# A change to a kernel

A Trainium2 kernel in raw Bass. Each change is traced through the code before it is run; then its result is given, and at the end why.

## The inputs

From the reference program:

~~~python
kernel_name = 'mk_flamingo_gated_d4_seqx_r8_5fb62d'
~~~

The reference program's inputs, by name, type and shape:

~~~text
x: float32 [4, 256, 256]
itok_BxS_13_99985: int32 [4, 256]
ctx_2048: float32 [4, 256, 256]
mask_Bx1xSxS_fk0: float32 [4, 1, 256, 256]
g_xattn: float32 [4]
g_ffn: float32 [4]
L0_ffn_gate_w: float32 [32, 256]
L0_ffn_Wg: float32 [32, 256, 96]
L0_ffn_Wu: float32 [32, 256, 96]
L0_ffn_Wd: float32 [32, 96, 256]
L0_ffn_cWg: float32 [16, 256, 128]
L0_ffn_cWu: float32 [16, 256, 128]
L0_ffn_cWd: float32 [16, 128, 256]
L1_xattn_Wq: float32 [256, 256]
L1_xattn_bq: float32 [256]
L1_xattn_Wkv: float32 [256, 512]
L1_xattn_bkv: float32 [512]
L1_xattn_Wp: float32 [256, 256]
L1_xattn_bp: float32 [256]
L1_ffn_gate_weight: float32 [128, 256]
L1_ffn_gate_up_proj: float32 [48, 192, 256]
L1_ffn_down_proj: float32 [48, 256, 96]
L1_ffn_old_to_new: int32 [128]
L2_xattn_Wq: float32 [256, 256]
L2_xattn_Wk: float32 [256, 256]
L2_xattn_Wv: float32 [256, 256]
L2_xattn_Wo: float32 [256, 256]
L2_xattn_gate: float32 [1, 32, 1, 1]
L2_ffn_gate_w: float32 [2, 256]
L2_ffn_w_gate: float32 [2, 1024, 256]
L2_ffn_w_up: float32 [2, 1024, 256]
L2_ffn_w_down: float32 [2, 256, 1024]
L3_ffn_w_gate: float32 [256, 8]
L3_ffn_w_gate_up: float32 [8, 256, 256]
L3_ffn_w_down: float32 [8, 128, 256]
L3_ffn_w_sh_gate_up: float32 [256, 1024]
L3_ffn_w_sh_down: float32 [512, 256]
~~~

## The kernel

This version passes the check below. Parts that the changes do not touch are left out, as marked.

~~~python
from contextlib import ExitStack
import numpy as np
import concourse.bass as bass
from concourse import mybir
F32 = mybir.dt.float32
F16 = mybir.dt.float16
I16 = mybir.dt.int16
I32 = mybir.dt.int32
ALU = mybir.AluOpType
ACT = mybir.ActivationFunctionType
AX = mybir.AxisListType
RMAX = bass.bass_isa.ReduceOp.max
P = 128
D = 256
KT = D // P
B, S = 4, 256
T = B * S
NT = T // P
HALF = 512
LAYERS = 8
# ... lines 21 to 26 stand in the diff
XT_ORDER = [0, 1, 2, 3, 4, 5, 7]
ROUTER = {1: (0, 32, 4), 3: (32, 128, 8), 5: (160, 2, 1), 7: (162, 8, 2)}
# ... lines 29 to 35 left out
CS = 256.0
HS = 16.0
GS = 256.0
# ... lines 39 to 47 stand in the diff
EPS = 1e-5
FP8_MAX = 448.0
HPG = 4
L2_HEADS, L2_DIM = 16, 16
L2_GROUPS = L2_HEADS // HPG
L2_UNITS = HPG * NT
L4_HEADS, L4_DIM = 32, 8
L4_GROUPS = L4_HEADS // HPG
L4_UNITS = HPG * B
AW_COLS = {"l2q": 0, "l2k": 256, "l2v": 512, "l2p": 768, "l4q": 1024, "l4k": 1280, "l4v": 1536, "l4o": 1792}
AWN = 2048
def build(nc, w_blocks, w_router, w_attn, x_in, ctxt, tok_ids, mask, g_all, l2_bias_rows, l2_bias_v,
          l4_gate, o2n_col, o2n_row, k_sel, k_rope, k_ident, k_ident16, k_tri, k_iota, out):
    ctx = ExitStack()
    with ctx:
        def sb(name, shape, dt=F32):
            return ctx.enter_context(nc.sbuf_tensor(name, shape, dt))
        def sem(name):
            return ctx.enter_context(nc.semaphore(name))
        s2_all = ctx.enter_context(nc.psum_tensor("s2_all", [P, 4, 512], F32))
        bank = [s2_all[:, i, :] for i in range(4)]
        s2 = [s2_all[:, 2 * i:2 * i + 2, :].rearrange("p a k -> p (a k)") for i in range(2)]
        bank += [ctx.enter_context(nc.psum_tensor(f"bank{i}", [P, 512], F32)) for i in range(4, 8)]
        bank16 = [b[:, :].bitcast(F16) for b in bank]
# ... lines 72 to 74 left out
        xt_hi = sb("xt_hi", [P, KT, T], F16)
        xt_lo = sb("xt_lo", [P, KT, T], F16)
# ... lines 77 to 80 left out
        rw_hi = sb("rw_hi", [P, KT, ROUTER_COLS], F16)
        rw_lo = sb("rw_lo", [P, KT, ROUTER_COLS], F16)
# ... lines 83 to 89 stand in the diff
        gated = ffbuf[:, T:2 * T].rearrange("p (s c) -> p s c", s=2)
        hid = ffbuf[:, 2 * T:3 * T].rearrange("p (s c) -> p s c", s=2)
# ... lines 92 to 94 left out
        ident16 = sb("ident16", [P, P], F16)
# ... lines 96 to 100 left out
        moments = sb("moments", [P, NT, 2])
        std = sb("std", [P, NT])
# ... lines 103 to 109 stand in the diff
        ids = sb("ids", [P, NT])
        id_ge = sb("id_ge", [P, 3, NT])
        small = sb("small", [P, 8, P])
        region = sb("region", [P, 6 * NT * D])
        R = NT * D
# ... lines 115 to 144 left out
        qn = region[:, 0:R].rearrange("p (t d) -> p t d", t=NT)
        kn = region[:, R:2 * R].rearrange("p (t d) -> p t d", t=NT)
        akn = region[:, 2 * R:3 * R].rearrange("p (t d) -> p t d", t=NT)
        tmp = region[:, 3 * R:4 * R].rearrange("p (t d) -> p t d", t=NT)
# ... lines 149 to 177 stand in the diff
        s_const = sem("s_const")
        s_map = sem("s_map")
# ... lines 180 to 200 left out
        s_gated = sem("s_gated")
# ... lines 202 to 207 stand in the diff
        s_ws = sem("s_ws")
# ... lines 209 to 227 left out
        a4_e = sem("a4_e")
        a4_ed = sem("a4_ed")
# ... lines 230 to 238 left out
        f6_wq = sem("f6_wq")
# ... lines 240 to 249 stand in the diff
                sp.dma_start(w_in[:, j, :], w_blocks[n]).then_inc(w_land[j], 16)
            sp.dma_start(x[:, :, :], x_in).then_inc(s_const, 16)
            sp.dma_start(ctxf, ctxt).then_inc(s_const, 16)
            sp.dma_start(ident[:, :], k_ident).then_inc(s_const, 16)
            sp.dma_start(ident16[:, :], k_ident16).then_inc(s_const, 16)
            sp.dma_start(bias_rows[:, :, :].rearrange("p a d -> p (a d)"), l2_bias_rows.partition_broadcast(P)
                         ).then_inc(s_const, 16)
            sp.dma_start(bias_v[:, :], l2_bias_v).then_inc(s_const, 16)
            sp.dma_start(rope[:, :, :, :], k_rope).then_inc(s_const, 16)
            sp.dma_start(gate4[:, :], l4_gate.partition_broadcast(P)).then_inc(s_const, 16)
            sp.dma_start(g_raw[:, :], g_all.partition_broadcast(P)).then_inc(s_const, 16)
# ... lines 261 to 267 stand in the diff
            with sp.Fori(1, RUN_BLOCKS // RING) as it:
                for j in range(RING):
                    sp.wait_ge(w_split, it * RING + (j + 1 - RING))
                    sp.dma_start(w_in[:, j, :], w_blocks[bass.ds(it * RING + j, 1)].rearrange("a p n -> (a p) n")
                                 ).then_inc(w_land[j], 16)
            sp.wait_ge(ln_var, LAYERS + 1)
# ... lines 274 to 276 left out
        def _(pool):
# ... lines 278 to 292 left out
            def ffn(l):
                first, blocks = FFN[l]
                it0, it1 = first // RING, (first + blocks) // RING
                if l == 0:
                    iteration(0, True)
# ... lines 298 to 345 stand in the diff
                if l == 2:
# ... lines 347 to 353 left out
        def _(pe):
            def mm3(outp, pairs, first=True, last=True):
                steps = [(a, c) for a, b, c, d in pairs] + [(a, d) for a, b, c, d in pairs] + \
                        [(b, c) for a, b, c, d in pairs]
                for n, (lhs, rhs) in enumerate(steps):
                    m = nc.tensor.matmul(outp, lhs, rhs, start=(first and n == 0),
                                         stop=(last and n == len(steps) - 1), skip_group_check=True)
                return m
# ... lines 362 to 373 left out
            def router(l):
                c0, ne, _ = ROUTER[l]
                for i in range(NT):
                    pairs = [(*x_tile(i)[k], rw_hi[:, k, c0:c0 + ne], rw_lo[:, k, c0:c0 + ne]) for k in range(KT)]
                    m = mm3(bank[4 + i // 4][:, (i % 4) * P:(i % 4) * P + ne], pairs)
                m.then_inc(s_logit, 1)
            def transpose_weights(l):
                f = FFN_ORDER.index(l)
                pe.wait_ge(s_ws, f + 1)
# ... lines 383 to 388 stand in the diff
                for a in range(3):
# ... lines 390 to 407 left out
            def ffn(l):
                first, blocks = FFN[l]
                it0, it1 = first // RING, (first + blocks) // RING
                def gate_up(it, k, fresh):
# ... lines 412 to 416 left out
                    for a in range(2):
                        pairs = [(w_hi[:, s, (2 * a + kk) * P:(2 * a + kk + 1) * P],
# ... lines 419 to 421 left out
                        m = mm3(bank[2 * h + a][:, :], pairs)
                    m.then_inc(s_gu, 1)
# ... lines 424 to 430 stand in the diff
                def down(it, k):
                    s, h = k // 2, k % 2
                    pe.wait_ge(s_hl, it * UNITS + (k + 1))
                    for t in range(4):
                        i = 4 * h + t
                        pair = (hid_hi[:, h, t * P:(t + 1) * P], hid_lo[:, h, t * P:(t + 1) * P],
# ... lines 437 to 479 left out
            def attention2():
# ... lines 481 to 493 left out
                for i in range(NT):
                    for c in range(KT):
                        m = nc.tensor.transpose(bank16[4 + i // 4][:, (i % 4) * D + c * P:(i % 4) * D + (c + 1) * P],
                                                vint[:, c, i * P:(i + 1) * P], ident16[:, :])
                m.then_inc(a2_vtp, 1)
# ... lines 499 to 519 stand in the diff
                                             start=(k == 0), stop=(k == NT - 1), skip_group_check=True)
                    m.then_inc(G[2, "pv"], 1)
                with pe.Fori(0, L2_GROUPS) as g:
                    pe.wait_ge(G[2, "staged"], g + 1)
                    for n, st in enumerate((q_st, k_st)):
                        for i in range(NT):
                            m = nc.tensor.transpose(bank16[4 + n][:, i * P:(i + 1) * P],
                                                    st[:, i, :, :].rearrange("p h c -> p (h c)"), ident16[:, :])
# ... lines 528 to 536 stand in the diff
                    values(g, L2_UNITS - 1)
                output_projection(2, "l2p")
            def attention4():
                project(x_tile, 0, "l4q", a4_p)
                project(x_tile, 4, "l4k", a4_p)
                pe.wait_ge(a4_ed, 1)
# ... lines 543 to 556 stand in the diff
                                                 q_t[r:r + 32, (2 * b + q) * P:(2 * b + q + 1) * P],
                                                 kk[r:r + 32, b * S:(b + 1) * S], start=True, stop=True,
# ... lines 559 to 604 stand in the diff
                for k in range(KT):
# ... lines 606 to 637 left out
        def _(act):
# ... lines 639 to 679 left out
            def attention2():
# ... lines 681 to 690 left out
                with act.Fori(0, L2_GROUPS) as g:
                    act.wait_ge(G[2, "tp"], g * 2 + 1)
                    nc.scalar.activation(q_t, bank16[4], ACT.Copy).then_inc(G[2, "te"], 1)
                    def evacuate(v):
                        act.wait_ge(G[2, "pt"], g * L2_UNITS + (v + 1))
                        if v >= 2:
                            act.wait_ge(G[2, "pv"], g * L2_UNITS + (v - 1))
                        nc.scalar.activation(p2_t[:, v % 2, :], bank_i16[4 + v % 2], ACT.Copy).then_inc(G[2, "ev_a"], 1)
                    for v in range(L2_UNITS):
                        h, i = v // NT, v % NT
                        act.wait_ge(G[2, "nb"], g * L2_UNITS + (v + 1))
                        if v >= 2:
                            act.wait_ge(G[2, "pt"], g * L2_UNITS + (v - 1))
# ... lines 704 to 710 stand in the diff
            def attention4():
                act.wait_ge(ln_xn, 4 * NT + 1)
                act.dma_start(mask_sb, mask).then_inc(a4_mask, 16)
                nc.scalar.activation(gate4[:, :], gate4[:, :], ACT.Tanh).then_inc(a4_gate, 1)
                def out(b0, dst, scale, n):
                    act.wait_ge(a4_p, n)
                    for b in range(4):
                        m = nc.scalar.activation(dst[:, 2 * b:2 * b + 2, :].rearrange("p t d -> p (t d)"),
# ... lines 719 to 755 stand in the diff
                act.dma_start(ctx6.rearrange("p (k t) -> p k t", k=KT), ctxt).then_inc(f6_ctx, 16)
# ... lines 757 to 760 left out
            act.wait_ge(s_const, 16 * LOADS)
            nc.scalar.activation(g_tanh[:, :], g_raw[:, :], ACT.Tanh).then_inc(s_setup_act, 1)
            nc.scalar.activation(c_hi[:, :, :], ctxf, ACT.Copy, scale=CS).then_inc(s_setup_act, 1)
            nc.scalar.activation(aw_hi[:, :, :], awf, ACT.Copy, scale=WS).then_inc(s_setup_act, 1)
# ... lines 765 to 770 stand in the diff
                    act.dma_start(o2n_c, o2n_col).then_inc(s_map, 16)
# ... lines 772 to 791 left out
        def _(dve):
            n_own = [0]
            def link(ins):
                n_own[0] += 1
                ins.then_inc(s_v, 1)
                dve.wait_ge(s_v, n_own[0])
# ... lines 798 to 949 left out
            def attention2():
# ... lines 951 to 993 left out
                with dve.Fori(0, L2_GROUPS) as g:
                    dve.wait_ge(G[2, "tp"], g * 2 + 2)
                    nc.vector.tensor_copy(k_t, bank16[5]).then_inc(G[2, "te"], 1)
                    def evacuate(v):
                        dve.wait_ge(G[2, "pt"], g * L2_UNITS + (v + 1))
                        if v >= 2:
                            dve.wait_ge(G[2, "pv"], g * L2_UNITS + (v - 1))
                        nc.vector.tensor_copy(p2_t[:, v % 2, :], bank_i16[4 + v % 2]).then_inc(G[2, "ev_v"], 1)
                    for v in range(L2_UNITS):
                        h, i = v // NT, v % NT
                        dve.wait_ge(G[2, "s"], g * L2_UNITS + (v + 1))
                        nc.vector.tensor_reduce(small[:, 0, v:v + 1], s2[v % 2], AX.X, ALU.max
                                                ).then_inc(G[2, "chain"], 1)
# ... lines 1007 to 1013 stand in the diff
                    dve.wait_ge(G[2, "chain"], g * (L2_UNITS + 1) + (L2_UNITS + 1))
                    dve.wait_ge(G[2, "pv"], g * L2_UNITS + L2_UNITS)
                    inv = small[:, 3, 0:L2_UNITS].rearrange("p (h t) -> p t h", h=HPG)
# ... lines 1017 to 1021 left out
            def attention4():
# ... lines 1023 to 1030 left out
                def rotate(y):
# ... lines 1032 to 1042 left out
                    link(m)
                    v = y.rearrange("p t (h d) -> p (t h) d", d=L4_DIM)
# ... lines 1045 to 1124 stand in the diff
                wide = [P, 16, P]
                xmax, wmax, wall = small[:, 2, 0:16], small[:, 0, 0:16], small[:, 1, 0:16]
                inv, prod = small[:, 3, 0:16], small[:, 3, 64:96]
# ... lines 1128 to 1181 left out
            for l in range(NLAYERS):
# ... lines 1183 to 1196 left out
                    attention4()
                if l == 6:
                    fp8_gemm()
            nc.vector.memset(small[:, 7, 0:1], 0.0).then_inc(ln_var, LAYERS + 1 - NLAYERS)
NLAYERS = 8
RUN_BLOCKS = max(f + n for l, (f, n) in FFN.items() if l < NLAYERS)
def selector():
    sel = np.zeros((P, BLOCKS * P), np.float16)
    def put(l, rows):
        c = FFN[l][0] * P + np.arange(len(rows))
        sel[rows, c] = 1.0
# ... lines 1208 to 1215 left out
    inv = 1.0 / 10000.0 ** (np.arange(0, L4_DIM, 2, dtype=np.float32) / L4_DIM)
# ... lines 1217 to 1220 left out
def kernel(**inputs):
# ... lines 1222 to 1230 left out
        return np.concatenate([cols(gate), cols(up), down.reshape(n, P, D)], axis=2)
# ... lines 1232 to 1278 left out
    for name, v in arrays.items():
        v = np.ascontiguousarray(v)
        feed[f"in_{name}"] = v
        args.append(nc.dram_tensor(f"in_{name}", v.shape, mybir.dt.from_np(v.dtype), kind="ExternalInput").ap())
# ... lines 1283 to 1287 left out
~~~

## The check

Each version is built for the chip and then run in the instruction-level simulator with its race detector on. The run must end, and the outputs must be finite and agree with the reference within bounds. A version can fail by a data race, a semaphore race, a deadlock, NaN or inf, wrong values, a read of memory that it has not written, or a refusal by the build. The simulator fills memory that was never written with NaN and refuses most reads of bytes that still belong to an earlier tile.

## Change 1, to the kernel above

~~~diff
--- before.py
+++ after.py
@@ -21,6 +21,7 @@
 FFN = {0: (0, 8), 1: (8, 40), 3: (48, 36), 5: (84, 16), 7: (100, 12)}
 FFN_ORDER = [0, 1, 3, 5, 7]
 BLOCKS = 112
+SEL_BLOCKS = max(n for _, n in FFN.values())
 RING = 4
 UNITS = 2 * RING
 ATTN_LAYERS = [2, 4]
@@ -39,9 +40,6 @@
 KS = 64.0
 XW = 1.0 / (XS * WS)
 CW = 1.0 / (CS * WS)
-VS = 16.0
-AVS = 1024.0
-PS = 1024.0
 MAGIC = 1.5 * 2.0 ** 23
 BIG = 3.0e38
 F32_MIN = float(np.finfo(np.float32).min)
@@ -83,7 +81,7 @@
         w_in = sb("w_in", [P, RING, 3 * D])
         w_hi = sb("w_hi", [P, RING, 3 * D], F16)
         w_lo = sb("w_lo", [P, RING, 3 * D], F16)
-        sel = sb("sel", [P, BLOCKS * P], F16)
+        sel = sb("sel", [P, SEL_BLOCKS * P], F16)
         cwt = sb("cwt", [P, T], F16)
         ffbuf = sb("ffbuf", [P, 3 * T])
         silu = ffbuf[:, 0:T].rearrange("p (s c) -> p s c", s=2)
@@ -103,7 +101,7 @@
         rstd = sb("rstd", [P, NT])
         eps = sb("eps", [P, 1])
         ws_col = sb("ws_col", [P, 1])
-        scratch = sb("scratch", [P, 2])
+        scratch = sb("scratch", [P, 3])
         weights = sb("weights", [P, NT, 64])
         wsplit = sb("wsplit", [P, NT, P], F16)
         ids_i = sb("ids_i", [P, NT], I32)
@@ -149,29 +147,29 @@
         vt = region[:, 2 * R:3 * R].rearrange("p (k t) -> p k t", k=KT)
         vint = region[:, 3 * R:3 * R + R // 2].bitcast(F16).rearrange("p (k t) -> p k t", k=KT)
         v16 = region[:, 4 * R:4 * R + R // 2].bitcast(F16).rearrange("p (t d) -> p t d", t=NT)
-        v16_lo = region[:, 4 * R + R // 2:5 * R].bitcast(F16).rearrange("p (t d) -> p t d", t=NT)
-        av16 = region[:, 5 * R:5 * R + R // 2].bitcast(F16).rearrange("p (t d) -> p t d", t=NT)
-        av16_lo = region[:, 5 * R + R // 2:6 * R].bitcast(F16).rearrange("p (t d) -> p t d", t=NT)
+        vn = region[:, 4 * R:5 * R].rearrange("p (t d) -> p t d", t=NT)
+        avn = region[:, 5 * R:6 * R].rearrange("p (t d) -> p t d", t=NT)
         on = xn
         bias_rows = sb("bias_rows", [P, 3, D])
         bias_v = sb("bias_v", [P, KT])
         rope = sb("rope", [P, 2, 2, L4_DIM])
         gate4 = sb("gate4", [P, L4_HEADS])
-        ag = sb("ag", [P, 11 * T], F16)
-        q_st = ag[:, 0:T].rearrange("p (t h c) -> p t h c", t=NT, h=HPG)
-        k_st = ag[:, T:2 * T].rearrange("p (t h c) -> p t h c", t=NT, h=HPG)
-        ak_st = ag[:, 2 * T:3 * T].rearrange("p (t h c) -> p t h c", t=NT, h=HPG)
-        q_t, k_t, ak_t = ag[:, 3 * T:4 * T], ag[:, 4 * T:5 * T], ag[:, 5 * T:6 * T]
-        v_st = ag[:, 6 * T:7 * T]
-        v2_st = v_st[:, 0:NT * 64].rearrange("p (t c) -> p t c", t=NT)
-        v4_st = v_st.rearrange("p (a t c) -> p a t c", a=4, t=NT)
-        p2 = ag[:, 7 * T:9 * T].bitcast(I16).rearrange("p (s k) -> p s k", s=2)
-        p2_f = ag[:, 7 * T:9 * T].rearrange("p (s k) -> p s k", s=2)
-        p2_t = ag[:, 9 * T:11 * T].rearrange("p (s k) -> p s k", s=2)
-        p4 = ag[:, 7 * T:11 * T].bitcast(F32).rearrange("p (s a q k) -> p s a q k", s=2, a=2, q=2)
+        ag = sb("ag", [P, 13 * T], F16)
+        staging = [[ag[:, (3 * s + n) * T:(3 * s + n + 1) * T].rearrange("p (t h c) -> p t h c", t=NT, h=HPG)
+                    for s in range(2)] for n in range(3)]
+        q_st, k_st = staging[0][0], staging[1][0]
+        q_t, k_t, ak_t = ag[:, 6 * T:7 * T], ag[:, 7 * T:8 * T], ag[:, 8 * T:9 * T]
+        v2_st = ak_t[:, 0:NT * 64].rearrange("p (t c) -> p t c", t=NT)
+        p2 = ag[:, 9 * T:11 * T].bitcast(I16).rearrange("p (s k) -> p s k", s=2)
+        p2_f = ag[:, 9 * T:11 * T].rearrange("p (s k) -> p s k", s=2)
+        p2_t = ag[:, 11 * T:13 * T].rearrange("p (s k) -> p s k", s=2)
+        p4 = ag[:, 9 * T:13 * T].bitcast(F32).rearrange("p (s a q k) -> p s a q k", s=2, a=2, q=2)
+        VC = L4_DIM + 1
+        v4_st = sb("v4_st", [P, 2, 2, NT, HPG * VC])
         mask_sb = ffbuf[:, 0:2 * T].rearrange("p (b q k) -> p b q k", b=B, q=2)
         masked = ffbuf[:, 2 * T:3 * T].rearrange("p (s q k) -> p s q k", s=2, q=2)
-        p4_hi, p4_lo = xt_hi, xt_lo
+        p4_t = [t.rearrange("p k t -> p (k t)").bitcast(F32).rearrange("p (s c) -> p s c", s=2)
+                for t in (xt_hi[:, :, :], xt_lo[:, :, :])]
         scales = small[:, 4:6, :].rearrange("p a (t h) -> p a t h", t=NT)
         scale_g = small[:, 6, 0:2 * NT * HPG].rearrange("p (a t h) -> p a t h", a=2, t=NT)
         block = ctx.enter_context(nc.Block())
@@ -202,6 +200,7 @@
         s_hid = sem("s_hid")
         s_hh = sem("s_hh")
         s_hl = sem("s_hl")
+        s_sel = sem("s_sel")
         s_logit = sem("s_logit")
         s_rexp_in = sem("s_rexp_in")
         s_rexp = sem("s_rexp")
@@ -240,10 +239,14 @@
         f6_mm = sem("f6_mm")
         G = {}
         for l in ATTN_LAYERS:
-            for name in ("staged", "pool", "tp", "te", "s", "nb", "exp", "pt", "ev_a", "ev_v", "pv", "free", "chain",
+            for name in ("staged", "pool", "tp", "te", "te_v", "s", "nb", "exp", "pt", "ev_a", "ev_v", "pv", "free", "chain",
                          "ot", "oh", "ol", "y"):
                 G[l, name] = sem(f"g{l}_{name}")
-        LOADS = 16
+        def evacuated2(g, v):
+            if v % 4 == 3:
+                return G[2, "ev_a"], g * (L2_UNITS // 4) + (v // 4 + 1)
+            return G[2, "ev_v"], g * (L2_UNITS // 4 * 3) + (v // 4 * 3 + v % 4 + 1)
+        LOADS = 15
         @block.sync
         def _(sp):
             def weight_block(n, j):
@@ -261,7 +264,6 @@
             sp.dma_start(ids_i[:, :], tok_ids).then_inc(s_const, 16)
             for j in range(RING):
                 weight_block(j, j)
-            sp.dma_start(sel[:, :], k_sel).then_inc(s_const, 16)
             sp.dma_start(rwf, w_router).then_inc(s_const, 16)
             for k in range(4):
                 sp.dma_start(awf[:, :, k * 512:(k + 1) * 512], w_attn[:, :, k * 512:(k + 1) * 512]).then_inc(s_const, 16)
@@ -298,48 +300,59 @@
                     it0 = 1
                 with pool.Fori(it0, it1) as it:
                     iteration(it, False)
-            def carry_wait():
-                nc.gpsimd.tensor_tensor(scratch[:, 0:1], ws_col[:, :], ws_col[:, :], ALU.mult)
+            def carry_wait(c):
+                nc.gpsimd.tensor_tensor(scratch[:, c:c + 1], ws_col[:, :], ws_col[:, :], ALU.mult)
             def attention2():
                 pool.wait_ge(a2_ready, 1)
                 pool.wait_ge(a2_v16, 1)
-                nc.gpsimd.memset(scratch[:, 1:2], 0.0).then_inc(G[2, "free"], 1)
+                nc.gpsimd.memset(scratch[:, 2:3], 0.0).then_inc(G[2, "free"], 1)
                 with pool.Fori(0, L2_GROUPS) as g:
                     c = bass.ds(g * 64, 64)
                     qv = qn[:, :, c].rearrange("p t (h d) -> p t h d", h=HPG)
                     kv = kn[:, :, c].rearrange("p t (h d) -> p t h d", h=HPG)
                     pool.wait_ge(G[2, "free"], g + 1)
-                    carry_wait()
+                    carry_wait(0)
                     nc.gpsimd.tensor_copy(q_st[:, :, :, 0:16], qv)
                     nc.gpsimd.tensor_copy(q_st[:, :, :, 16:32], qv)
                     nc.gpsimd.tensor_copy(k_st[:, :, :, 0:16], kv).then_inc(G[2, "pool"], 1)
                     nc.gpsimd.tensor_copy(v2_st, v16[:, :, c])
                     nc.gpsimd.tensor_copy(scale_g, scales[:, :, :, bass.ds(g * HPG, HPG)])
                     pool.wait_ge(G[2, "pool"], g + 1)
-                    carry_wait()
+                    carry_wait(1)
                     nc.gpsimd.tensor_tensor(k_st[:, :, :, 16:32], kv, k_st[:, :, :, 0:16], ALU.subtract
                                             ).then_inc(G[2, "staged"], 1)
             def attention4():
                 pool.wait_ge(a4_ready, 1)
-                nc.gpsimd.memset(scratch[:, 1:2], 0.0).then_inc(G[4, "free"], 1)
-                with pool.Fori(0, L4_GROUPS) as g:
+                nc.gpsimd.memset(v4_st[:, :, :, :, :].rearrange("p s a t c -> p (s a t c)"), 1.0).then_inc(G[4, "free"], 1)
+                pool.wait_ge(G[4, "free"], 1)
+                def stage(g, s, peeled):
                     c = bass.ds(g * 32, 32)
-                    pool.wait_ge(G[4, "free"], g + 1)
-                    carry_wait()
-                    st = [(q_st, qn, (0, 8), (16, 24)), (k_st, kn, (0, 16), (8, 24)), (ak_st, akn, (0, 16), (8, 24))]
+                    if not peeled:
+                        pool.wait_ge(G[4, "tp"], g * 3 - 3)
+                        pool.wait_ge(G[4, "pv"], g * L4_UNITS - L4_UNITS)
+                        carry_wait(0)
+                    st = [(staging[0][s], qn, (0, 8), (16, 24)), (staging[1][s], kn, (0, 16), (8, 24)),
+                          (staging[2][s], akn, (0, 16), (8, 24))]
                     for dst, src, hi, lo in st:
                         v = src[:, :, c].rearrange("p t (h d) -> p t h d", h=HPG)
                         for o_ in hi:
                             nc.gpsimd.tensor_copy(dst[:, :, :, o_:o_ + 8], v).then_inc(G[4, "pool"], 1)
-                    for a_, src in enumerate((v16, v16_lo, av16, av16_lo)):
-                        nc.gpsimd.tensor_copy(v4_st[:, a_, :, :], src[:, :, c])
                     pool.wait_ge(G[4, "pool"], g * 6 + 6)
-                    carry_wait()
+                    carry_wait(1)
                     for dst, src, hi, lo in st:
                         v = src[:, :, c].rearrange("p t (h d) -> p t h d", h=HPG)
                         for o_ in lo:
-                            nc.gpsimd.tensor_tensor(dst[:, :, :, o_:o_ + 8], v, dst[:, :, :, 0:8], ALU.subtract
-                                                    ).then_inc(G[4, "staged"], 1)
+                            nc.gpsimd.tensor_tensor(dst[:, :, :, o_:o_ + 8], v, dst[:, :, :, 0:8], ALU.subtract)
+                    for a_, src in enumerate((vn, avn)):
+                        m = nc.gpsimd.tensor_copy(
+                            v4_st[:, s, a_, :, :].rearrange("p t (h c) -> p t h c", h=HPG)[:, :, :, 0:L4_DIM],
+                            src[:, :, c].rearrange("p t (h d) -> p t h d", h=HPG))
+                    m.then_inc(G[4, "staged"], 1)
+                for s in range(2):
+                    stage(s, s, True)
+                with pool.Fori(1, L4_GROUPS // 2) as pair:
+                    for s in range(2):
+                        stage(pair * 2 + s, s, False)
             for l in range(NLAYERS):
                 if l in FFN:
                     ffn(l)
@@ -383,6 +396,7 @@
                 for i in range(NT):
                     m = nc.tensor.transpose(bank16[6][:, i * P:(i + 1) * P], wsplit[:, i, :], ident16[:, :])
                 m.then_inc(s_cwt_ps, 1)
+                pe.wait_ge(s_sel, 16 * (f + 1))
                 pe.wait_ge(s_cwt, f + 1)
             def map_experts():
                 pe.wait_ge(m_old, 1)
@@ -424,7 +438,7 @@
                 def combine(it, k):
                     h = k % 2
                     pe.wait_ge(s_silu, it * UNITS + (k + 1))
-                    c = it * (RING * P) + (k // 2) * P
+                    c = it * (RING * P) + (k // 2 - first) * P
                     w = sel[:, c:c + P] if isinstance(c, int) else sel[:, bass.ds(c, P)]
                     nc.tensor.matmul(bank[2 * h][:, :], w, cwt[:, h * HALF:(h + 1) * HALF],
                                      start=True, stop=True, skip_group_check=True).then_inc(s_cw, 1)
@@ -499,21 +513,20 @@
                 pe.wait_ge(a2_v16, 1)
                 def scores(g, v):
                     r, i = 32 * (v // NT), v % NT
-                    if v >= 2:
-                        pe.wait_ge(G[2, "exp"], g * L2_UNITS + (v - 1))
                     for h in range(2):
                         m = nc.tensor.matmul(bank[2 * (v % 2) + h][:, :], q_t[r:r + 32, i * P:(i + 1) * P],
                                              k_t[r:r + 32, h * HALF:(h + 1) * HALF], start=True, stop=True)
                     m.then_inc(G[2, "s"], 1)
                 def turn(g, v):
-                    pe.wait_ge(G[2, "exp"], g * L2_UNITS + (v + 1))
+                    if v >= 2:
+                        pe.wait_ge(*evacuated2(g, v - 2))
                     for k in range(NT):
                         m = nc.tensor.transpose(bank16[4 + v % 2][:, k * P:(k + 1) * P],
                                                 p2_f[:, v % 2, k * P:(k + 1) * P], ident16[:, :])
                     m.then_inc(G[2, "pt"], 1)
                 def values(g, v):
                     h, i = v // NT, v % NT
-                    pe.wait_ge(G[2, "ev_a" if v % 2 else "ev_v"], g * (L2_UNITS // 2) + (v // 2 + 1))
+                    pe.wait_ge(*evacuated2(g, v))
                     for k in range(NT):
                         m = nc.tensor.matmul(bank[6][:, i * 64 + h * 16:i * 64 + (h + 1) * 16],
                                              p2_t[:, v % 2, k * P:(k + 1) * P], v2_st[:, k, h * 16:(h + 1) * 16],
@@ -528,9 +541,11 @@
                         m.then_inc(G[2, "tp"], 1)
                     pe.wait_ge(G[2, "te"], g * 2 + 2)
                     scores(g, 0)
+                    scores(g, 1)
                     for v in range(L2_UNITS):
-                        if v + 1 < L2_UNITS:
-                            scores(g, v + 1)
+                        pe.wait_ge(G[2, "exp"], g * L2_UNITS + (v + 1))
+                        if v + 2 < L2_UNITS:
+                            scores(g, v + 2)
                         turn(g, v)
                         if v:
                             values(g, v - 1)
@@ -543,14 +558,11 @@
                 project(x_tile, 0, "l4v", a4_p)
                 pe.wait_ge(a4_e, 1)
                 project(c_tile, 4, "l4k", a4_p)
-                pe.wait_ge(a4_ed, 2)
+                pe.wait_ge(a4_e, 2)
                 project(c_tile, 0, "l4v", a4_p)
                 def scores(g, u):
                     b, h = u // HPG, u % HPG
                     r = 32 * h
-                    if u >= 2:
-                        pe.wait_ge(G[4, "exp"], g * L4_UNITS + (u - 1))
-                        pe.wait_ge(G[4, "nb"], g * L4_UNITS + (u - 1))
                     for a_, kk in enumerate((k_t, ak_t)):
                         for q in range(2):
                             m = nc.tensor.matmul(bank[2 * (u % 2) + a_][:, q * S:(q + 1) * S],
@@ -559,46 +571,52 @@
                                                  skip_group_check=True)
                     m.then_inc(G[4, "s"], 1)
                 def turn(g, u):
-                    pe.wait_ge(G[4, "exp"], g * L4_UNITS + (u + 1))
-                    if u:
-                        pe.wait_ge(G[4, "ev_v"], g * L4_UNITS + u)
                     for a_ in range(2):
+                        if u:
+                            pe.wait_ge(G[4, ("ev_a", "ev_v")[a_]], g * L4_UNITS + u)
                         for k in range(2):
                             for q in range(2):
                                 m = nc.tensor.transpose(bank[4 + a_][:, k * S + q * P:k * S + (q + 1) * P],
                                                         p4[:, u % 2, a_, q, k * P:(k + 1) * P], ident[:, :])
-                    m.then_inc(G[4, "pt"], 1)
-                def values(g, u):
+                        m.then_inc(G[4, "pt"], 1)
+                def values(g, u, s):
                     b, h = u // HPG, u % HPG
-                    pe.wait_ge(G[4, "ev_v"], g * L4_UNITS + (u + 1))
                     for a_ in range(2):
+                        pe.wait_ge(G[4, ("ev_a", "ev_v")[a_]], g * L4_UNITS + (u + 1))
                         for q in range(2):
-                            o_ = bank[6][:, a_ * D + (2 * b + q) * 32 + h * 8:a_ * D + (2 * b + q) * 32 + h * 8 + 8]
-                            pairs = []
+                            c = (2 * b + q) * HPG * VC + h * VC
                             for k in range(2):
-                                c = slice(a_ * HALF + k * S + q * P, a_ * HALF + k * S + (q + 1) * P)
-                                pairs.append((p4_hi[:, u % 2, c], p4_lo[:, u % 2, c],
-                                              v4_st[:, 2 * a_, 2 * b + k, h * 8:h * 8 + 8],
-                                              v4_st[:, 2 * a_ + 1, 2 * b + k, h * 8:h * 8 + 8]))
-                            m = mm3(o_, pairs)
+                                m = nc.tensor.matmul(bank[6 + a_][:, c:c + VC],
+                                                     p4_t[a_][:, u % 2, k * S + q * P:k * S + (q + 1) * P],
+                                                     v4_st[:, s, a_, 2 * b + k, h * VC:(h + 1) * VC],
+                                                     start=(k == 0), stop=(k == 1), skip_group_check=True)
                     m.then_inc(G[4, "pv"], 1)
-                with pe.Fori(0, L4_GROUPS) as g:
-                    pe.wait_ge(G[4, "staged"], g * 6 + 6)
-                    for n, st in enumerate((q_st, k_st, ak_st)):
-                        bb = (4, 5, 7)[n]
-                        for i in range(NT):
-                            m = nc.tensor.transpose(bank16[bb][:, i * P:(i + 1) * P],
-                                                    st[:, i, :, :].rearrange("p h c -> p (h c)"), ident16[:, :])
-                        m.then_inc(G[4, "tp"], 1)
-                    pe.wait_ge(G[4, "te"], g * 3 + 3)
-                    scores(g, 0)
-                    for u in range(L4_UNITS):
-                        if u + 1 < L4_UNITS:
-                            scores(g, u + 1)
-                        turn(g, u)
-                        if u:
-                            values(g, u - 1)
-                    values(g, L4_UNITS - 1)
+                with pe.Fori(0, L4_GROUPS // 2) as pair:
+                    for s in range(2):
+                        g = pair * 2 + s
+                        pe.wait_ge(G[4, "staged"], g + 1)
+                        for n in range(3):
+                            if n == 2:
+                                pe.wait_ge(G[4, "te"], g * 2 + 1)
+                            for i in range(NT):
+                                m = nc.tensor.transpose(bank16[(4, 5, 4)[n]][:, i * P:(i + 1) * P],
+                                                        staging[n][s][:, i, :, :].rearrange("p h c -> p (h c)"),
+                                                        ident16[:, :])
+                            m.then_inc(G[4, "tp"], 1)
+                        pe.wait_ge(G[4, "te"], g * 2 + 2)
+                        pe.wait_ge(G[4, "te_v"], g + 1)
+                        scores(g, 0)
+                        scores(g, 1)
+                        for u in range(L4_UNITS):
+                            pe.wait_ge(G[4, "exp"], g * L4_UNITS + (u + 1))
+                            if u + 2 < L4_UNITS:
+                                scores(g, u + 2)
+                            turn(g, u)
+                            if u == 1:
+                                pe.wait_ge(G[4, "free"], g + 1)
+                            if u:
+                                values(g, u - 1, s)
+                        values(g, L4_UNITS - 1, s)
                 output_projection(4, "l4o")
             def fp8_gemm():
                 pe.wait_ge(f6_xq, 1)
@@ -704,7 +722,7 @@
                         nc.scalar.activation(p2[:, v % 2, :], s2[v % 2], ACT.Exp, bias=small[:, 1, v:v + 1],
                                              scale=scale_g[:, 0, i, h:h + 1], accum_out=small[:, 2, v:v + 1]
                                              ).then_inc(G[2, "exp"], 1)
-                        if v and v % 2 == 0:
+                        if v % 4 == 0 and v:
                             evacuate(v - 1)
                     evacuate(L2_UNITS - 1)
                 output_projection(2)
@@ -719,37 +737,38 @@
                                                  bank[b0 + b][:, :], ACT.Copy, scale=scale)
                     m.then_inc(a4_e, 1)
                 out(4, kn, XW, 2)
-                out(0, v16, XW * VS, 3)
+                out(0, vn, XW, 3)
                 out(4, akn, CW * KS, 4)
-                out(0, av16, CW * AVS, 5)
-                with act.Fori(0, L4_GROUPS) as g:
-                    act.wait_ge(G[4, "tp"], g * 3 + 1)
-                    nc.scalar.activation(q_t, bank16[4], ACT.Copy).then_inc(G[4, "te"], 1)
-                    act.wait_ge(G[4, "tp"], g * 3 + 3)
-                    nc.scalar.activation(ak_t, bank16[7], ACT.Copy).then_inc(G[4, "te"], 1)
-                    def evacuate(u):
-                        act.wait_ge(G[4, "pt"], g * L4_UNITS + (u + 1))
-                        if u >= 2:
-                            act.wait_ge(G[4, "pv"], g * L4_UNITS + (u - 1))
-                        for a_ in range(2):
-                            m = nc.scalar.activation(p4_hi[:, u % 2, a_ * HALF:(a_ + 1) * HALF], bank[4 + a_][:, :],
-                                                     ACT.Copy)
-                        m.then_inc(G[4, "ev_a"], 1)
-                    for u in range(L4_UNITS):
-                        act.wait_ge(G[4, "nb"], g * L4_UNITS + (u + 1))
-                        if u >= 2:
-                            act.wait_ge(G[4, "pt"], g * L4_UNITS + (u - 1))
-                        for a_ in range(2):
-                            for q in range(2):
-                                c = a_ * 32 + 2 * u + q
-                                src = masked[:, u % 2, q, :] if a_ == 0 else bank[2 * (u % 2) + 1][:, q * S:(q + 1) * S]
-                                m = nc.scalar.activation(p4[:, u % 2, a_, q, :], src, ACT.Exp,
-                                                         bias=small[:, 1, c:c + 1], scale=1.0 if a_ == 0 else 1.0 / KS,
-                                                         accum_out=small[:, 2, c:c + 1])
-                        m.then_inc(G[4, "exp"], 1)
-                        if u:
-                            evacuate(u - 1)
-                    evacuate(L4_UNITS - 1)
+                out(0, avn, CW, 5)
+                with act.Fori(0, L4_GROUPS // 2) as pair:
+                    for s in range(2):
+                        g = pair * 2 + s
+                        act.wait_ge(G[4, "tp"], g * 3 + 1)
+                        nc.scalar.activation(q_t, bank16[4], ACT.Copy).then_inc(G[4, "te"], 1)
+                        act.wait_ge(G[4, "tp"], g * 3 + 3)
+                        nc.scalar.activation(ak_t, bank16[4], ACT.Copy).then_inc(G[4, "te"], 1)
+                        def evacuate(u):
+                            act.wait_ge(G[4, "pt"], g * (2 * L4_UNITS) + (2 * u + 1))
+                            if u >= 2:
+                                act.wait_ge(G[4, "pv"], g * L4_UNITS + (u - 1))
+                            nc.scalar.activation(p4_t[0][:, u % 2, :], bank[4][:, :], ACT.Copy
+                                                 ).then_inc(G[4, "ev_a"], 1)
+                        for u in range(L4_UNITS):
+                            act.wait_ge(G[4, "nb"], g * L4_UNITS + (u + 1))
+                            if u >= 2:
+                                act.wait_ge(G[4, "pt"], g * (2 * L4_UNITS) + (2 * u - 2))
+                            for a_ in range(2):
+                                for q in range(2):
+                                    c = a_ * 32 + 2 * u + q
+                                    src = (masked[:, u % 2, q, :] if a_ == 0
+                                           else bank[2 * (u % 2) + 1][:, q * S:(q + 1) * S])
+                                    m = nc.scalar.activation(p4[:, u % 2, a_, q, :], src, ACT.Exp,
+                                                             bias=small[:, 1, c:c + 1],
+                                                             scale=1.0 if a_ == 0 else 1.0 / KS)
+                            m.then_inc(G[4, "exp"], 1)
+                            if u:
+                                evacuate(u - 1)
+                        evacuate(L4_UNITS - 1)
                 output_projection(4)
             def fp8_gemm():
                 act.wait_ge(ln_xn, 6 * NT + 1)
@@ -765,6 +784,9 @@
             nc.scalar.activation(rw_hi[:, :, :], rwf, ACT.Copy, scale=WS).then_inc(s_setup_act, 1)
             for l in range(NLAYERS):
                 norm(l)
+                if l in FFN:
+                    first, blocks = FFN[l]
+                    act.dma_start(sel[:, 0:blocks * P], k_sel[:, first * P:(first + blocks) * P]).then_inc(s_sel, 16)
                 if l == 3:
                     act.wait_ge(ln_xn, 3 * NT + 1)
                     act.dma_start(o2n_r, o2n_row.partition_broadcast(P)).then_inc(s_map, 16)
@@ -1007,7 +1029,7 @@
                         dve.wait_ge(G[2, "chain"], g * (L2_UNITS + 1) + (v + 1))
                         nc.vector.tensor_scalar(small[:, 1, v:v + 1], small[:, 0, v:v + 1], scale_g[:, 1, i, h:h + 1],
                                                 float(np.log(255.0)), ALU.mult, ALU.add).then_inc(G[2, "nb"], 1)
-                        if v % 2:
+                        if v % 4:
                             evacuate(v - 1)
                     dve.wait_ge(G[2, "exp"], g * L2_UNITS + L2_UNITS)
                     nc.vector.reciprocal(small[:, 3, 0:L2_UNITS], small[:, 2, 0:L2_UNITS]).then_inc(G[2, "chain"], 1)
@@ -1045,80 +1067,64 @@
                     w = tmp.rearrange("p t (h d) -> p (t h) d", d=L4_DIM)
                     nc.vector.tensor_tensor(v[:, :, 0:4], v[:, :, 0:4], w[:, :, 0:4], ALU.subtract)
                     link(nc.vector.tensor_tensor(v[:, :, 4:8], v[:, :, 4:8], w[:, :, 4:8], ALU.add))
-                def low(b0, hi, lo, scale, n):
-                    dve.wait_ge(a4_e, n)
-                    for b in range(4):
-                        t = slice(2 * b, 2 * b + 2)
-                        m = nc.vector.scalar_tensor_tensor(out=lo[:, t, :].rearrange("p t d -> p (t d)"),
-                                                           in0=bank[b0 + b][:, :], scalar=scale,
-                                                           in1=hi[:, t, :].rearrange("p t d -> p (t d)"),
-                                                           op0=ALU.mult, op1=ALU.subtract)
-                    return m
-                low(0, v16, v16_lo, XW * VS, 2).then_inc(a4_ed, 1)
                 rotate(qn)
                 rotate(kn)
-                link(low(0, av16, av16_lo, CW * AVS, 4))
+                dve.wait_ge(a4_e, 4)
                 dve.wait_ge(a4_mask, 16)
                 link(nc.vector.tensor_scalar(mask_sb, mask_sb, F32_MIN, None, ALU.max))
                 dve.wait_ge(a4_gate, 1)
                 nc.vector.memset(small[:, 7, 0:1], 0.0).then_inc(a4_ready, 1)
-                with dve.Fori(0, L4_GROUPS) as g:
-                    def chain(ins, n):
-                        ins.then_inc(G[4, "chain"], 1)
-                        dve.wait_ge(G[4, "chain"], g * (L4_UNITS + 4) + n)
-                    dve.wait_ge(G[4, "tp"], g * 3 + 2)
-                    nc.vector.tensor_copy(k_t, bank16[5]).then_inc(G[4, "te"], 1)
-                    def evacuate(u):
-                        dve.wait_ge(G[4, "ev_a"], g * L4_UNITS + (u + 1))
-                        for a_ in range(2):
-                            c = slice(a_ * HALF, (a_ + 1) * HALF)
-                            m = nc.vector.tensor_tensor(p4_lo[:, u % 2, c], bank[4 + a_][:, :], p4_hi[:, u % 2, c],
-                                                        ALU.subtract)
-                        m.then_inc(G[4, "ev_v"], 1)
-                    for u in range(L4_UNITS):
-                        b = u // HPG
-                        dve.wait_ge(G[4, "s"], g * L4_UNITS + (u + 1))
-                        nc.vector.tensor_reduce(small[:, 0, 32 + 2 * u:32 + 2 * u + 2],
-                                                bank[2 * (u % 2) + 1][:, :].rearrange("p (q k) -> p q k", q=2),
-                                                AX.X, ALU.max)
-                        for q in range(2):
-                            m = nc.vector.tensor_tensor_reduce(out=masked[:, u % 2, q, :],
-                                                               in0=bank[2 * (u % 2)][:, q * S:(q + 1) * S],
-                                                               in1=mask_sb[:, b, q, :], scale=1.0, scalar=F32_MIN,
-                                                               op0=ALU.add, op1=ALU.max,
-                                                               accum_out=small[:, 0, 2 * u + q:2 * u + q + 1])
-                        chain(m, u + 1)
-                        nc.vector.tensor_scalar(small[:, 1, 2 * u:2 * u + 2], small[:, 0, 2 * u:2 * u + 2], -1.0,
-                                                float(np.log(PS)), ALU.mult, ALU.add)
-                        nc.vector.tensor_scalar(small[:, 1, 32 + 2 * u:32 + 2 * u + 2],
-                                                small[:, 0, 32 + 2 * u:32 + 2 * u + 2], -1.0 / KS,
-                                                float(np.log(PS)), ALU.mult, ALU.add).then_inc(G[4, "nb"], 1)
-                        if u:
-                            evacuate(u - 1)
-                    evacuate(L4_UNITS - 1)
-                    n = L4_UNITS
-                    rm, ra = small[:, 3, 0:32], small[:, 3, 32:64]
-                    t_m = tmp[:, 0:4, :].rearrange("p a d -> p (a d)")[:, 0:256]
-                    t_a = tmp[:, 4:8, :].rearrange("p a d -> p (a d)")[:, 0:256]
-                    chain(nc.vector.reciprocal(small[:, 3, 0:64], small[:, 2, 0:64]), n + 1)
-                    nc.vector.tensor_scalar(rm, rm, 1.0 / VS, None, ALU.mult)
-                    chain(nc.vector.tensor_scalar(ra, ra, 1.0 / AVS, None, ALU.mult), n + 2)
-                    ra4 = ra.rearrange("p (b h q) -> p b h q", b=B, h=HPG)
-                    gt = gate4[:, bass.ds(g * HPG, HPG)].unsqueeze(1).unsqueeze(3).broadcast_to([P, B, HPG, 2])
-                    chain(nc.vector.tensor_tensor(ra4, ra4, gt, ALU.mult), n + 3)
-                    dve.wait_ge(G[4, "pv"], g * L4_UNITS + L4_UNITS)
-                    for a_, (r_, t_) in enumerate(((rm, t_m), (ra, t_a))):
-                        for b in range(B):
-                            inv = r_[:, 8 * b:8 * b + 8].rearrange("p (h q) -> p q h", q=2)
-                            sl = slice(64 * b, 64 * b + 64)
-                            m = nc.vector.tensor_tensor(t_[:, sl].rearrange("p (q h d) -> p q h d", q=2, h=HPG),
-                                                        bank[6][:, a_ * D + 64 * b:a_ * D + 64 * b + 64]
-                                                        .rearrange("p (q h d) -> p q h d", q=2, h=HPG),
-                                                        inv.unsqueeze(3).broadcast_to([P, 2, HPG, L4_DIM]), ALU.mult)
-                    chain(m, n + 4)
-                    nc.vector.tensor_tensor(on[:, :, bass.ds(g * 32, 32)], t_m.rearrange("p (t c) -> p t c", t=NT),
-                                            t_a.rearrange("p (t c) -> p t c", t=NT), ALU.add
-                                            ).then_inc(G[4, "free"], 1)
+                with dve.Fori(0, L4_GROUPS // 2) as pair:
+                    for s in range(2):
+                        g = pair * 2 + s
+                        def chain(ins, n):
+                            ins.then_inc(G[4, "chain"], 1)
+                            dve.wait_ge(G[4, "chain"], g * (L4_UNITS + 3) + n)
+                        dve.wait_ge(G[4, "tp"], g * 3 + 2)
+                        nc.vector.tensor_copy(k_t, bank16[5]).then_inc(G[4, "te_v"], 1)
+                        def evacuate(u):
+                            dve.wait_ge(G[4, "pt"], g * (2 * L4_UNITS) + (2 * u + 2))
+                            if u >= 2:
+                                dve.wait_ge(G[4, "pv"], g * L4_UNITS + (u - 1))
+                            nc.vector.tensor_copy(p4_t[1][:, u % 2, :], bank[5][:, :]).then_inc(G[4, "ev_v"], 1)
+                        for u in range(L4_UNITS):
+                            b = u // HPG
+                            dve.wait_ge(G[4, "s"], g * L4_UNITS + (u + 1))
+                            nc.vector.tensor_reduce(small[:, 0, 32 + 2 * u:32 + 2 * u + 2],
+                                                    bank[2 * (u % 2) + 1][:, :].rearrange("p (q k) -> p q k", q=2),
+                                                    AX.X, ALU.max)
+                            for q in range(2):
+                                m = nc.vector.tensor_tensor_reduce(out=masked[:, u % 2, q, :],
+                                                                   in0=bank[2 * (u % 2)][:, q * S:(q + 1) * S],
+                                                                   in1=mask_sb[:, b, q, :], scale=1.0, scalar=F32_MIN,
+                                                                   op0=ALU.add, op1=ALU.max,
+                                                                   accum_out=small[:, 0, 2 * u + q:2 * u + q + 1])
+                            chain(m, u + 1)
+                            nc.vector.tensor_scalar(small[:, 1, 2 * u:2 * u + 2], small[:, 0, 2 * u:2 * u + 2], -1.0,
+                                                    None, ALU.mult)
+                            nc.vector.tensor_scalar(small[:, 1, 32 + 2 * u:32 + 2 * u + 2],
+                                                    small[:, 0, 32 + 2 * u:32 + 2 * u + 2], -1.0 / KS,
+                                                    None, ALU.mult).then_inc(G[4, "nb"], 1)
+                            if u:
+                                evacuate(u - 1)
+                        evacuate(L4_UNITS - 1)
+                        n = L4_UNITS
+                        o_m, o_a = (bank[6 + a_][:, 0:NT * HPG * VC].rearrange("p (t h c) -> p t h c", t=NT, h=HPG)
+                                    for a_ in range(2))
+                        rm, ra = (small[:, 3, 32 * a_:32 * a_ + 32].rearrange("p (t h) -> p t h", h=HPG)
+                                  for a_ in range(2))
+                        t_m, t_a = (tmp[:, a_, :].rearrange("p (t h d) -> p t h d", t=NT, h=HPG) for a_ in range(2))
+                        wide = [P, NT, HPG, L4_DIM]
+                        dve.wait_ge(G[4, "pv"], g * L4_UNITS + L4_UNITS)
+                        nc.vector.reciprocal(rm, o_m[:, :, :, L4_DIM])
+                        chain(nc.vector.reciprocal(ra, o_a[:, :, :, L4_DIM]), n + 1)
+                        gt = gate4[:, bass.ds(g * HPG, HPG)].unsqueeze(1).broadcast_to([P, NT, HPG])
+                        chain(nc.vector.tensor_tensor(ra, ra, gt, ALU.mult), n + 2)
+                        nc.vector.tensor_tensor(t_m, o_m[:, :, :, 0:L4_DIM], rm.unsqueeze(3).broadcast_to(wide), ALU.mult)
+                        chain(nc.vector.tensor_tensor(t_a, o_a[:, :, :, 0:L4_DIM], ra.unsqueeze(3).broadcast_to(wide),
+                                                      ALU.mult), n + 3)
+                        nc.vector.tensor_tensor(on[:, :, bass.ds(g * 32, 32)].rearrange("p t (h d) -> p t h d", h=HPG),
+                                                t_m, t_a, ALU.add).then_inc(G[4, "free"], 1)
                 output_projection(4)
             def fp8_gemm():
                 q16, e16 = (v.rearrange("p (n c) -> p n c", c=P) for v in (q6, e6))
~~~

### Trace

1. Hunks in order.
 - Constants: `SEL_BLOCKS` = 40; VS, AVS, PS go.
 - `sel` shrinks; `scratch` gets 3 columns.
 - Views: `vn`, `avn` in float32; `ag` 13T; double `staging`; `v2_st` on `ak_t`; new `v4_st`; `p4_t` over xt_hi/xt_lo.
 - Semaphores `s_sel`, `te_v`; `evacuated2`; LOADS 15.
 - SP: the sel load goes.
 - Pool: two-slot staging in layer 4.
 - PE: sel wait and index; layer 2 lookahead of two; layer 4 projection wait, scores, turn, values.
 - ACT: evacuation split, layer 4 evacuations, sel DMA.
 - DVE: evacuation split, both `low` calls removed, new layer 4 tail.

2. Loads. The s_const DMAs were x, ctxf, ident, ident16, bias_rows, bias_v, rope, gate4, g_raw (9), ids, sel, rwf and four awf: 16. Without sel there are 15, equal to LOADS.

3. Space. sel frees 72*128*2 = 18432 B. `ag` adds 4096, `v4_st` 2*2*8*36*4 = 4608, scratch 4. The total shrinks.

4. sel. Layer 1 has first = 8 and it from 2: c = 2*512 + (0-8)*128 = 0. The last block is it = 11, k//2 = 3: 5632+(3-8)*128 = 4992 = 39*128, inside 40 blocks. Layer 7: it = 25, 12800-12800 = 0. PE waits `s_sel` 16*(f+1), one DMA per FFN layer. Can the next DMA overwrite sel while combine reads? It is issued after `norm(l)` on ACT. The body of norm is left out; its data come from the previous layer's result, which follows every combine. No fault shows in the printed lines.

5. Layer 2. L2_UNITS = 32. DVE evacuates v-1 when v%4 is nonzero: 0,1,2,4,5,6,...,30, 24 per group. ACT evacuates 3,7,...,27 and then 31, 8 per group. `evacuated2` gives v=3: ev_a 8g+1; v=4: ev_v 24g+4, both matching. Before turn(v) PE waits for evacuation v-2, so bank 4+v%2 is free. scores(v+2) follows exp v, so banks 2*(v%2) and +1 have been read by ACT, and by DVE through nb. Is there a cycle at v=4? ACT evacuate(3) needs turn(3), which needs exp(3) (already issued) and DVE evacuate(1), which DVE does at its v=2. It closes. p2_t slots still wait for pv of v-2. `v2_st` takes 512 of the 1024 elements of ak_t, idle in layer 2.

6. Layer 4 Pool. The memset of v4_st precedes `free` = 1, which Pool waits for. Groups 0 and 1 are peeled; for g=2 it waits tp >= 3 and pv >= 16, so group 0 has left slot 0. The pool count is 6 per group, matching g*6+6. `staged` rises once per group and PE waits g+1. The last group, g=7, waits tp 18 and pv 96, which end group 5; correct.

7. Layer 4 PE/ACT/DVE. te is ACT only, 2 per group; te_v is DVE only. The third transpose reuses bank 4 after te 2g+1. pt rises twice per unit: ACT's evacuation of u waits 32g+2u+1, DVE's 32g+2u+2. ACT's exp of u waits 2u-2, which is turn(u-2) complete, freeing p4[u%2]. turn(u) waits ev_a and ev_v separately before banks 4 and 5. values(0) waits `free` g+1, so DVE has read banks 6 and 7 of g-1. scores(u+2) follows exp u, which follows nb u, so masked and banks 0-3 are clear. For u=15, PE's final values waits ev 16g+16, supplied by the trailing evacuations. No cycle.

8. Shapes. p4 takes 4T float16 = 2048 float32 = 2*2*2*256. p4_t is 1024 float32 as [2,512]. Outputs reach 8*36 = 288 columns of one bank. Both matmul operands are float32. Each pair with start/stop finishes before the next start; a start clears bits and not data, as the Trainium skill's PSUM page states. Column 8 of v4_st stays 1.0, so it gives the sum; scales XW, CW and 1/KS cancel. The chain count is 16+3 = 19, as in `L4_UNITS + 3`. No DVE instruction takes two PSUM tensors.

9. Projection phase. ACT calls `out(4, kn, XW, 2)` for a4_e = 1, vn for 2, akn for 3, avn for 4. PE reuses banks 0-3 for the context v after a4_e 2, so vn is out. The first a4_ed wait remains; it came before the v projection in the old kernel, so its increment belongs to the left-out q evacuation on DVE, not to the removed `low`.

10. Waits that left with `low`. The old DVE order was `low(0, v16, v16_lo, XW * VS, 2)`, whose first line is `dve.wait_ge(a4_e, 2)`, then `rotate(qn)`, `rotate(kn)`. That wait also covered kn, since a4_e = 1 marks ACT's write of kn. Now the order is `rotate(qn)`, `rotate(kn)`, and only then `dve.wait_ge(a4_e, 4)`. What orders ACT's write of kn before DVE's reading and in-place writing in `rotate(kn)`? `link` waits only on s_v, DVE's own semaphore. qn comes from a4_p 1, which says nothing about the k projection (a4_p 2) or ACT's evacuation. The engines run independently unless a semaphore stands between them, as the Trainium skill's architecture overview says. ACT can still be writing kn while DVE rotates it.

11. Could a left-out line close this? Part of `rotate` and the eight lines before it are not printed. rotate takes only y, with no count, and the old code needed no further wait there. No printed line orders the pair.

12. Remaining: Pool's reads of kn, akn, vn, avn follow a4_ready, after a4_e 4, and are safe.

13. Weighing. The loop counts, slots and shapes close. The one open place is kn between ACT's `out(4, kn, XW, 2)` and DVE's `rotate(kn)`, exposed by removing the a4_e wait. It lacks an order on every schedule, so the detector should report a data race in layer 4, unless an unprinted wait exists. The forecast is a data race.

Verdict before the run: it fails with a data race (chance of passing: 30 in 100).

### Result

The version passed the check.

## Why change 1 passed

A near version failed with a semaphore race:

~~~text
SemaphoreRace: PE (I-4152) waits for semaphore $187 g4_te >= 1, which can be met by Activation (I-5799) (incremented it to 1) and also by DVE (I-7644) (incremented it to 2): on hardware the wait may pass after either.
~~~

From that version to this one (the hunks that bear on the fault; 7 others are left out):

~~~diff
--- before.py
+++ after.py
@@ -240,5 +240,5 @@
         G = {}
         for l in ATTN_LAYERS:
-            for name in ("staged", "pool", "tp", "te", "s", "nb", "exp", "pt", "ev_a", "ev_v", "pv", "free", "chain",
+            for name in ("staged", "pool", "tp", "te", "te_v", "s", "nb", "exp", "pt", "ev_a", "ev_v", "pv", "free", "chain",
                          "ot", "oh", "ol", "y"):
                 G[l, name] = sem(f"g{l}_{name}")
@@ -598,5 +598,5 @@
                         for n in range(3):
                             if n == 2:
-                                pe.wait_ge(G[4, "te"], g * 3 + 1)
+                                pe.wait_ge(G[4, "te"], g * 2 + 1)
                             for i in range(NT):
                                 m = nc.tensor.transpose(bank16[(4, 5, 4)[n]][:, i * P:(i + 1) * P],
@@ -604,5 +604,6 @@
                                                         ident16[:, :])
                             m.then_inc(G[4, "tp"], 1)
-                        pe.wait_ge(G[4, "te"], g * 3 + 3)
+                        pe.wait_ge(G[4, "te"], g * 2 + 2)
+                        pe.wait_ge(G[4, "te_v"], g + 1)
                         scores(g, 0)
                         scores(g, 1)
@@ -1081,5 +1082,5 @@
                             dve.wait_ge(G[4, "chain"], g * (L4_UNITS + 3) + n)
                         dve.wait_ge(G[4, "tp"], g * 3 + 2)
-                        nc.vector.tensor_copy(k_t, bank16[5]).then_inc(G[4, "te"], 1)
+                        nc.vector.tensor_copy(k_t, bank16[5]).then_inc(G[4, "te_v"], 1)
                         def evacuate(u):
                             dve.wait_ge(G[4, "pt"], g * (2 * L4_UNITS) + (2 * u + 2))
~~~

The new layer 4 loop could most easily break at PE's middle wait. PE transposes q into bank 4 and k into bank 5, then reuses bank 4 for the third transpose, so ACT's copy of bank 4 into `q_t` must finish first. `pe.wait_ge(G[4, "te"], g * 2 + 1)` guards this, and it is sound because ACT alone raises `te`. Its second increment waits for `tp` 3g+3, which PE raises only after passing that wait, so 2g+1 can mean only the `q_t` copy.

The near version let DVE's `k_t` copy raise `te` too, and PE waited `g * 3 + 1`. The message says `te >= 1` can be met by Activation or by DVE. Had DVE come first, PE could have overwritten bank 4 while ACT read it (not run on a chip). The rule, that one partial count must not be reachable by unordered increments of two engines, comes from the message. The passing version sends DVE's copy to `te_v` and makes PE wait `te` 2g+2 and `te_v` g+1 before `scores`. The full-total wait on shared `te` in layer 2, `g * 2 + 2`, needs both copies and is not ambiguous.

The trace in hindsight. The forecast was wrong. Step 10 fails: it took the removal of `dve.wait_ge(a4_e, 2)` as proof that nothing orders ACT's `out(4, kn, XW, 2)` before `rotate(kn)`. Most of `rotate` and the opening of DVE's layer 4 routine were not printed, and step 11 conceded this, yet step 13 claimed a missing order "on every schedule". The printed lines supported only an open question. The pass shows no such race in the simulator, so an order likely stands in the left-out lines; which line gives it is not shown. Step 9 likewise guessed that the `a4_ed` increment belongs to a q evacuation on DVE.

Step 7 reached the decisive fact, "te is ACT only, 2 per group; te_v is DVE only", but did not ask what the middle wait would mean if both engines shared one semaphore. The bank list `(4, 5, 4)[n]` beside the wait at `n == 2` shows why that mattered. The one fault the trace feared, on `kn`, was not found in the passing version.

To carry over. When a loop reuses a PSUM bank after a partial count, check that only one engine, or only ordered increments, can supply that count. When a removed wait may be replaced in unprinted lines, keep the resulting race an open question rather than a certainty.
